# A change to a kernel

A Trainium2 kernel in raw Bass. Each change is traced through the code before it is run; then its result is given, and at the end why.

## The inputs

From the reference program:

~~~python
kernel_name = 'mk_conv_attn_hybrid_d2_conv_nchw512_r4_e19f9f'
~~~

The reference program's inputs, by name, type and shape:

~~~text
x: float32 [16, 128, 16, 16]
L0_conv_Wq: float32 [128, 128, 3, 3]
L0_conv_Wk: float32 [128, 128, 3, 3]
L0_conv_Wv: float32 [128, 128, 3, 3]
L0_conv_Wc: float32 [128, 128, 3, 3]
L0_conv_gamma: float32 [128]
L0_conv_beta: float32 [128]
L1_attn_wq_s: float32 [128, 128]
L1_attn_wk_s: float32 [128, 128]
L1_attn_wv_r: float32 [128, 32]
L1_attn_wq_r: float32 [128, 128]
L1_attn_wk_ret: float32 [16, 16]
L1_attn_w_out: float32 [128, 128]
L1_ffn_Wg: float32 [128, 8]
L1_ffn_W1: float32 [8, 128, 512]
L1_ffn_W2: float32 [8, 512, 128]
~~~

## The kernel

This version passes the check below. Parts that the changes do not touch are left out, as marked.

~~~python
from contextlib import ExitStack
import concourse.bass as bass
from concourse import mybir
F32 = mybir.dt.float32
F32R = mybir.dt.float32r
I32 = mybir.dt.int32
U32 = mybir.dt.uint32
ALU = mybir.AluOpType
ACT = mybir.ActivationFunctionType
AX = mybir.AxisListType
P = 128
NI, HW = 16, 16
PIX = HW * HW
TOK = NI * PIX
PAD = HW + 2
CH = 512
NCH = TOK // CH
G = CH // P
TAPS = [(dy, dx) for dy in range(3) for dx in range(3)]
NEG = -1.0e30
EPS = 1e-5
def f32(ap):
    return ap.bitcast(F32)
def need(eng, semaphore, count):
    if not isinstance(count, int) or count > 0:
        eng.wait_ge(semaphore, count)
def split_product(pe, out, w_h, w_l, x_h, x_l, start, stop):
    pe.matmul(out, w_h, x_h, start=start, stop=False)
    pe.matmul(out, w_h, x_l, start=False, stop=False)
    return pe.matmul(out, w_l, x_h, start=False, stop=stop)
def conv_attention(nc, sb, sem, bank, pad_h, pad_l, resid, virt, ident, wc_h, wc_l, x_chwn, x_cnhw,
                   w_qkv, w_c, stats, ones, power, ret_blocks, late_loads, d_wkretT):
    scale = float(P) ** -0.5
    with ExitStack() as ctx:
        x_raw = sb("x_raw", [P, HW, HW * NI], where=ctx)
        w_raw = sb("w_raw", [P, 4, 9, P], where=ctx)
        w_h = sb("w_h", [P, 3, 9, P], F32R, ctx)
        w_l = sb("w_l", [P, 3, 9, P], F32R, ctx)
        qkv = sb("qkv", [P, 3, CH], where=ctx)
        mask = sb("mask", [P, P], where=ctx)
        scores = sb("scores", [P, G, P], where=ctx)
        expd = sb("expd", [P, G, P], where=ctx)
        probs = sb("probs", [P, G, P], where=ctx)
        probs_t = sb("probs_t", [P, G, P], where=ctx)
        v_tok = sb("v_tok", [P, G, P], where=ctx)
        row_max = sb("row_max", [P, G], where=ctx)
# ... lines 47 to 53 stand in the diff
        ident_zeroed = sem("ident_zeroed")
        ident_ready = sem("ident_ready")
        mask_steps = sem("mask_steps")
        x_high = sem("x_high")
        x_ready = sem("x_ready")
        w_high = sem("w_high")
        w_ready = sem("w_ready")
        conv_done = [sem(f"conv_{n}_done") for n in "qkv"]
        conv_copied = [sem(f"conv_{n}_copied") for n in "qkv"]
        a_scores = sem("a_scores")
        v_turned = sem("v_turned")
        v_tok_ready = sem("v_tok_ready")
        masked = sem("masked")
        maxed = sem("maxed")
        shifted = sem("shifted")
        a_exp = sem("a_exp")
        summed = sem("summed")
        inverted = sem("inverted")
        probs_ready = sem("probs_ready")
        probs_turned = sem("probs_turned")
        probs_t_ready = sem("probs_t_ready")
        a_out = sem("a_out")
        virt_ready = sem("virt_ready")
        ps_conv, ps_s, ps_vt, ps_pt, ps_o = bank[0:3], bank[3], bank[4], bank[5], bank[6]
        grid_h = pad_h[:, :].rearrange("p (h c) -> p h c", h=PAD)
        grid_l = pad_l[:, :].rearrange("p (h c) -> p h c", h=PAD)
# ... lines 80 to 93 stand in the diff
            sp.wait_ge(blocks_zeroed, 1)
            for row in range(0, P, 16):
                sp.dma_start(ret_blocks[row:row + 16, row:row + 16], d_wkretT).then_inc(late_loaded, 16)
            sp.wait_ge(late_loaded, 16 * (1 + len(late_loads) + 8))
        @block.gpsimd
        def _(pool):
            for grid in (grid_h, grid_l):
                pool.memset(f32(grid[:, 0:PAD:PAD - 1, :]), 0.0).then_inc(border_zeroed, 1)
                columns = grid[:, 1:PAD - 1, :].rearrange("p h (c n) -> p h c n", n=NI)
                pool.memset(f32(columns[:, :, 0:PAD:PAD - 1, :]), 0.0).then_inc(border_zeroed, 1)
            pool.memset(ident[:, :], 0.0).then_inc(ident_zeroed, 1)
            pool.memset(ret_blocks[:, :], 0.0).then_inc(blocks_zeroed, 1)
            pool.memset(power[:, :], -0.5)
            pool.memset(ones[:, :], 1.0 / P)
            pool.memset(mask[:, :], 0.0).then_inc(mask_steps, 1)
            pool.wait_ge(ident_zeroed, 1)
            pool.affine_select(out=ident[:, :], in_=ident[:, :], compare_op=ALU.not_equal, fill=1.0, base=0,
                               pattern=[[-1, P]], channel_multiplier=1).then_inc(ident_ready, 1)
            blocks = mask[:, :].rearrange("p (b n) -> p b n", n=NI)
            pool.wait_ge(mask_steps, 1)
            pool.affine_select(out=blocks, in_=blocks, compare_op=ALU.is_ge, fill=NEG, base=0,
                               pattern=[[-NI, P // NI], [0, NI]], channel_multiplier=1).then_inc(mask_steps, 1)
            pool.wait_ge(mask_steps, 2)
            pool.affine_select(out=blocks, in_=blocks, compare_op=ALU.is_ge, fill=NEG, base=NI - 1,
                               pattern=[[NI, P // NI], [0, NI]], channel_multiplier=-1).then_inc(mask_steps, 1)
        def rows(grid, i):
# ... lines 120 to 129 stand in the diff
            weight_high(0)
# ... lines 131 to 141 stand in the diff
                need(act, v_turned, c)
                nc.scalar.activation(qkv[:, j, :], ps_conv[j][:, :], ACT.Copy).then_inc(conv_copied[j], 1)
            def exponent(c):
                act.wait_ge(shifted, c + 1)
                need(act, probs_ready, c)
                nc.scalar.activation(expd[:, :, :], scores[:, :, :], ACT.Exp, scale=scale).then_inc(a_exp, 1)
            def turn_probs(c):
                act.wait_ge(probs_turned, c + 1)
                need(act, a_out, c)
                nc.scalar.activation(probs_t[:, :, :], ps_pt[:, :].rearrange("p (g n) -> p g n", g=G),
                                     ACT.Copy).then_inc(probs_t_ready, 1)
            for j in range(3):
                copies(0, j)
            def step(c):
                exponent(c)
                copies(c + 1, 0)
                turn_probs(c)
                copies(c + 1, 1)
                copies(c + 1, 2)
            step(0)
            with act.Fori(1, NCH - 1) as c:
                step(c)
            exponent(NCH - 1)
# ... lines 165 to 174 stand in the diff
                                        ALU.subtract).then_inc(x_ready, count)
            weight_low(0)
# ... lines 177 to 188 stand in the diff
                need(dve, a_out, c)
                nc.vector.tensor_copy(v_tok[:, :, :], ps_vt[:, :].rearrange("p (g n) -> p g n", g=G)
                                      ).then_inc(v_tok_ready, 1)
            def softmax(c):
                dve.wait_ge(a_scores, c + 1)
                need(dve, a_exp, c)
                nc.vector.tensor_tensor(scores[:, :, :], ps_s[:, :].rearrange("p (g n) -> p g n", g=G),
                                        mask[:, :].unsqueeze(1).broadcast_to([P, G, P]), ALU.add
                                        ).then_inc(masked, 1)
                dve.wait_ge(masked, c + 1)
                nc.vector.tensor_reduce(row_max[:, :], scores[:, :, :], AX.X, ALU.max).then_inc(maxed, 1)
                dve.wait_ge(maxed, c + 1)
                nc.vector.tensor_tensor(scores[:, :, :], scores[:, :, :],
                                        row_max[:, :].unsqueeze(2).broadcast_to([P, G, P]), ALU.subtract
                                        ).then_inc(shifted, 1)
                turn_v(c)
                dve.wait_ge(a_exp, c + 1)
                nc.vector.tensor_reduce(row_sum[:, :], expd[:, :, :], AX.X, ALU.add).then_inc(summed, 1)
                dve.wait_ge(summed, c + 1)
                nc.vector.reciprocal(row_inv[:, :], row_sum[:, :]).then_inc(inverted, 1)
                dve.wait_ge(inverted, c + 1)
                need(dve, probs_turned, c)
                nc.vector.tensor_tensor(probs[:, :, :], expd[:, :, :],
                                        row_inv[:, :].unsqueeze(2).broadcast_to([P, G, P]), ALU.mult
                                        ).then_inc(probs_ready, 1)
            def store_virt(c):
                dve.wait_ge(a_out, c + 1)
                dst = virt[:, :, bass.ds(2 * c, 2), :]
                nc.vector.tensor_copy(dst, ps_o[:, :].rearrange("p (h w n) -> p n h w", h=2, w=HW)
                                      ).then_inc(virt_ready, 1)
                dve.wait_ge(virt_ready, c + 1)
                for n in range(NI):
                    nc.vector.bn_stats(stats[:, n, bass.ds(c, 1)].rearrange("p c s -> p (c s)"),
                                       virt[:, n, bass.ds(2 * c, 2)].rearrange("p h w -> p (h w)"))
            softmax(0)
            store_virt(0)
            with dve.Fori(1, NCH) as c:
                softmax(c)
                store_virt(c)
        @block.tensor
        def _(pe):
            def convolve(c, j):
# ... lines 231 to 236 stand in the diff
                                         grid_l[:, bass.ds(2 * c + dy, 2), span], t == 0, t == 8)
                last.then_inc(conv_done[j], 1)
            def score(c):
                pe.wait_ge(conv_copied[0], c + 1)
                pe.wait_ge(conv_copied[1], c + 1)
                need(pe, masked, c)
                for g in range(G):
                    part = slice(g * P, (g + 1) * P)
                    last = pe.matmul(ps_s[:, part], qkv[:, 0, part], qkv[:, 1, part], start=True, stop=True)
                last.then_inc(a_scores, 1)
                pe.wait_ge(conv_copied[2], c + 1)
                need(pe, v_tok_ready, c)
                for g in range(G):
                    part = slice(g * P, (g + 1) * P)
                    last = pe.transpose(ps_vt[:, part], qkv[:, 2, part], ident[:, :])
                last.then_inc(v_turned, 1)
            def turn(c):
                pe.wait_ge(probs_ready, c + 1)
                need(pe, probs_t_ready, c)
                for g in range(G):
                    last = pe.transpose(ps_pt[:, g * P:(g + 1) * P], probs[:, g, :], ident[:, :])
                last.then_inc(probs_turned, 1)
            def attend(c):
                pe.wait_ge(probs_t_ready, c + 1)
                pe.wait_ge(v_tok_ready, c + 1)
                need(pe, virt_ready, c)
                for g in range(G):
                    last = pe.matmul(ps_o[:, g * P:(g + 1) * P], v_tok[:, g, :], probs_t[:, g, :],
                                     start=True, stop=True)
# ... lines 266 to 273 stand in the diff
                convolve(c + 1, 0)
                turn(c)
                convolve(c + 1, 1)
                attend(c)
                convolve(c + 1, 2)
            step(0)
            with pe.Fori(1, NCH - 1) as c:
                step(c)
            score(NCH - 1)
            turn(NCH - 1)
            attend(NCH - 1)
def image_norm(nc, sb, sem, bank, pad_h, pad_l, stats, gb, ones, power, norm_a, norm_b):
    with ExitStack() as ctx:
        chan = sb("chan", [P, NI, 2], where=ctx)
        off = sb("off", [P, NI], where=ctx)
        spread = sb("spread", [P, NI], where=ctx)
        mu = sb("mu", [P, NI], where=ctx)
        var = sb("var", [P, NI], where=ctx)
        border2_zeroed = sem("border2_zeroed")
        chan_done = sem("chan_done")
        mean_summed = sem("mean_summed")
        b_steps = sem("b_steps")
        var_summed = sem("var_summed")
        rstd_done = sem("rstd_done")
        block = ctx.enter_context(nc.Block())
        @block.gpsimd
        def _(pool):
            for pad in (pad_h, pad_l):
                grid = pad[:, :].rearrange("p (n h w) -> p n h w", n=NI, h=PAD)
                pool.memset(f32(grid[:, :, 0:PAD:PAD - 1, :]), 0.0).then_inc(border2_zeroed, 1)
                pool.memset(f32(grid[:, :, 1:PAD - 1, 0:PAD:PAD - 1]), 0.0).then_inc(border2_zeroed, 1)
            pool.wait_ge(b_steps, 4)
            pool.tensor_tensor(norm_a[:, :], var[:, :], power[:, :], ALU.pow).then_inc(rstd_done, 1)
        @block.vector
        def _(dve):
            for n in range(NI):
                nc.vector.bn_aggr(chan[:, n, :], stats[:, n].rearrange("p c s -> p (c s)")).then_inc(chan_done, 1)
            dve.wait_ge(mean_summed, 1)
            nc.vector.tensor_copy(mu[:, :], bank[0][:, 0:NI]).then_inc(b_steps, 1)
            dve.wait_ge(b_steps, 1)
            nc.vector.tensor_tensor(off[:, :], chan[:, :, 0], mu[:, :], ALU.subtract).then_inc(b_steps, 1)
            dve.wait_ge(b_steps, 2)
            nc.vector.tensor_tensor(spread[:, :], off[:, :], off[:, :], ALU.mult).then_inc(b_steps, 1)
            dve.wait_ge(b_steps, 3)
            nc.vector.tensor_tensor(off[:, :], spread[:, :], chan[:, :, 1], ALU.add).then_inc(var_summed, 1)
            dve.wait_ge(var_summed, 2)
            nc.vector.tensor_scalar(var[:, :], bank[1][:, 0:NI], EPS, None, ALU.add).then_inc(b_steps, 1)
            dve.wait_ge(rstd_done, 1)
            nc.vector.tensor_scalar(norm_a[:, :], norm_a[:, :], gb[:, 0:1], None, ALU.mult).then_inc(b_steps, 1)
            dve.wait_ge(b_steps, 5)
            nc.vector.tensor_tensor(off[:, :], mu[:, :], norm_a[:, :], ALU.mult).then_inc(b_steps, 1)
            dve.wait_ge(b_steps, 6)
            nc.vector.tensor_scalar(norm_b[:, :], off[:, :], -1.0, gb[:, 1:2], ALU.mult, ALU.add).then_inc(b_steps, 1)
        @block.tensor
        def _(pe):
            pe.wait_ge(chan_done, NI)
            pe.matmul(bank[0][:, 0:NI], ones[:, :], chan[:, :, 0], start=True, stop=True).then_inc(mean_summed, 1)
            pe.wait_ge(var_summed, 1)
            pe.matmul(bank[1][:, 0:NI], ones[:, :], off[:, :], start=True, stop=True).then_inc(var_summed, 1)
def token_attention(nc, sb, sem, bank, pad_h, pad_l, resid, virt, z2_h, z2_l, logits, ident, wc_h, wc_l, norm_a,
                    norm_b, power, wq, wk, wvr, wqr_t, ret_blocks, wout, wg, f_w1, f_w2, qk_rows):
    S, D = 8, 16
    NP = S // 2
    NR = 160
    RV = 34
    RVW = 96
    with ExitStack() as ctx:
        t_chunk = sb("t_chunk", [P, CH], where=ctx)
        z_tok = sb("z_tok", [P, G, P], where=ctx)
        zt = sb("zt", [P, CH], where=ctx)
        zt_h = sb("zt_h", [P, CH], F32R, ctx)
        zt_l = sb("zt_l", [P, CH], F32R, ctx)
        wq_h = sb("wq_h", [P, P], F32R, ctx)
        wq_l = sb("wq_l", [P, P], F32R, ctx)
        wk_h = sb("wk_h", [P, P], F32R, ctx)
        wk_l = sb("wk_l", [P, P], F32R, ctx)
        w_tok = sb("w_tok", [P, NR], where=ctx)
        qk = sb("qk", [P, 4, CH], F32R, ctx)
        k_h, k_l, q_h, q_l = (qk[:, n] for n in range(4))
        q_stack = sb("q_stack", [P, 2, NP, CH], F32R, ctx)
# ... lines 354 to 441 left out
        def tail_norm(g):
            return 2 * g + 3 if not isinstance(g, int) or g < NCH - 2 else NCH + g
# ... lines 444 to 448 left out
        def _(sp):
            def stack(g, ring):
                def bounce(first, signal):
                    sp.dma_start(qk_rows[bass.ds(g, 1), first:first + 2].rearrange("g n c t -> c (g n) t"),
                                 f32(qk[:, first:first + 2, :])).then_inc(signal, 16)
                def fill_k(b):
                    at = slice(b * PIX, (b + 1) * PIX)
                    for slot, n in enumerate((0, 0, 1)):
                        src = qk_rows[bass.ds(g, 1), n, :, at].rearrange("g (p a r) t -> a r (g p) t", p=NP, a=2)
                        for a in range(2):
                            row = 32 * slot + D * a
                            sp.dma_start(f32(k_stack[row:row + D, ring, a:S:2, at]), src[a]).then_inc(stacked[b], 16)
                def fill_q(b):
                    at = slice(b * PIX, (b + 1) * PIX)
                    for slot, n in enumerate((2, 3, 2)):
                        src = qk_rows[bass.ds(g, 1), n, :, at].rearrange("g (p r) t -> r (g p) t", p=NP)
                        sp.dma_start(f32(q_stack[32 * slot:32 * slot + 32, ring, :, at]), src
                                     ).then_inc(stacked[b], 16)
                sp.wait_ge(k_ready, g + 1)
                bounce(0, k_bounced)
                sp.wait_ge(q_ready, g + 1)
                bounce(2, q_bounced)
                sp.wait_ge(k_bounced, 16 * (g + 1))
                fill_k(0)
                sp.wait_ge(q_bounced, 16 * (g + 1))
# ... lines 474 to 476 left out
            sp.wait_ge(stack_init, 2)
            stack(0, 0)
            stack(1, 1)
            with sp.Fori(1, NCH // 2) as pair:
                stack(2 * pair, 0)
                stack(2 * pair + 1, 1)
            sp.wait_ge(tok_done, 2 * NCH)
            sp.wait_ge(t_kept, NCH)
            for n in range(EW):
                if n >= len(staging):
                    sp.wait_ge(ew_split, 2 * (n - len(staging) + 1))
                src = f_w1[:, n] if n < 8 else f_w2[:, n - 8].rearrange("p f o -> p (f o)")
                sp.dma_start(staging[n % 3], src).then_inc(ew_loaded[n % 3], 16)
        @block.gpsimd
        def _(pool):
# ... lines 492 to 508 left out
            def low_z2(g, norms):
                pool.wait_ge(ln_power, norms)
                pool.wait_ge(z2_steps, 2 * g + 2)
                pool.tensor_tensor(chunk(z2_l, g), z2_f[:, :], f32(chunk(z2_h, g)), ALU.subtract
# ... lines 513 to 521 left out
            def split_block(n):
                high, low = ew_h[:, n * CH:(n + 1) * CH], ew_l[:, n * CH:(n + 1) * CH]
                pool.wait_ge(ew_loaded[n % 3], 16 * (n // 3 + 1))
                pool.tensor_copy(high, staging[n % 3]).then_inc(ew_split, 1)
                pool.wait_ge(ew_split, 2 * n + 1)
                pool.tensor_tensor(low, staging[n % 3], f32(high), ALU.subtract).then_inc(ew_split, 1)
# ... lines 528 to 539 left out
        def _(act):
# ... lines 541 to 543 left out
            def high(n):
                act.wait_ge(y_done, n + 1)
                nc.scalar.activation(img_h[:, n, 1:1 + HW, 1:1 + HW], virt[:, n], ACT.Copy).then_inc(y_high, 1)
            def image_pair(pair):
                for n in (2 * pair, 2 * pair + 1):
                    normalise(n)
                for n in (2 * pair, 2 * pair + 1):
                    high(n)
            image_pair(0)
            image_pair(1)
            nc.scalar.activation(wq_h[:, :], wq[:, :], ACT.Copy, scale=float(D) ** -0.5).then_inc(wa_high, 1)
            nc.scalar.activation(wk_h[:, :], wk[:, :], ACT.Copy).then_inc(wa_high, 1)
            for pair in range(2, 6):
                image_pair(pair)
            def keep_t(g):
                act.wait_ge(t_ready, g + 1)
                nc.scalar.activation(chunk(resid, g), t_chunk[:, :], ACT.Copy).then_inc(t_kept, 1)
            def split_zt(g):
                act.wait_ge(z_turned, g + 1)
                nc.scalar.activation(zt[:, :], ps_conv[:, :], ACT.Copy).then_inc(zt_steps, 1)
                act.wait_ge(zt_steps, 2 * g + 1)
                nc.scalar.activation(zt_h[:, :], zt[:, :], ACT.Copy).then_inc(zt_steps, 1)
            def split_k(g):
                need(act, k_bounced, 16 * g)
                act.wait_ge(k_done, g + 1)
                nc.scalar.activation(k_h, ps_conv[:, :], ACT.Copy).then_inc(k_high, 1)
            def split_q(g):
                need(act, q_bounced, 16 * g)
                act.wait_ge(q_done, g + 1)
                nc.scalar.activation(q_h, ps_x[:, :], ACT.Copy).then_inc(q_high, 1)
            def keep_tok(g, half, ring):
                act.wait_ge(tok_done, 2 * g + half + 1)
                need(act, pv_done, 2 * S * (g - 1))
                src = (ps_x, ps_conv)[half][:, 0:2 * NR].rearrange("p (j f) -> p j f", j=2)
                two = slice(2 * half, 2 * half + 2)
                nc.scalar.activation(r_query[:, g, two, :], src[:, :, 0:P], ACT.Copy).then_inc(tok_copied, 1)
                nc.scalar.activation(rvx[:, ring, two, 0:2 * D], src[:, :, P:NR], ACT.Copy).then_inc(tok_copied, 1)
            def place_max(g, b, ring, src=ps_x):
                act.wait_ge(m_turned, 2 * g + b + 1)
                for p in (2, 3):
                    nc.scalar.activation(q_stack[96:100, ring, p, b * PIX:(b + 1) * PIX],
                                         src[32 * p:32 * p + 4, 0:PIX], ACT.Copy).then_inc(m_odd, 1)
# ... lines 586 to 590 left out
            def keep_ret(g, b, half):
                act.wait_ge(pv_done, 2 * S * g + S * b + 4 * half + 4)
                need(act, ret_steps, RS * (2 * g + b - 1))
                nc.scalar.activation(ret[:, b, 4 * half:4 * half + 4].rearrange("p s i f -> p (s i f)"),
                                     ps_pv[half][:, 0:8 * RV], ACT.Copy).then_inc(ret_copied, 1)
# ... lines 596 to 598 left out
            def keep_o(g):
                act.wait_ge(o_turned, g + 1)
                nc.scalar.activation(o_t[:, :], ps_x[:, :], ACT.Copy).then_inc(o_t_ready, 1)
            def keep_t2(g):
                act.wait_ge(t2_ready, g + 1)
                nc.scalar.activation(chunk(resid, g), t2_chunk[:, :], ACT.Copy).then_inc(t2_kept, 1)
            def split_z2(g):
                act.wait_ge(z2_turned, g + 1)
                act.wait_ge(t2_kept, g + 1)
                nc.scalar.activation(z2_f[:, :], ps_conv[:, :], ACT.Copy).then_inc(z2_steps, 1)
                act.wait_ge(z2_steps, 2 * g + 1)
                nc.scalar.activation(chunk(z2_h, g), z2_f[:, :], ACT.Copy).then_inc(z2_steps, 1)
            def keep_logits(g):
                act.wait_ge(routed, g + 1)
                nc.scalar.activation(logits[:, bass.ds(g * G, G), :],
                                     ps_conv[:, 0:G * S].rearrange("p (j e) -> p j e", j=G), ACT.Copy
# ... lines 615 to 679 left out
        def _(dve):
            def low(n):
                dve.wait_ge(y_high, n + 1)
                inside = img_l[:, n, 1:1 + HW, 1:1 + HW]
                nc.vector.tensor_tensor(inside, virt[:, n], f32(img_h[:, n, 1:1 + HW, 1:1 + HW]), ALU.subtract
                                        ).then_inc(y_ready, 1)
            for n in range(4):
                low(n)
            dve.wait_ge(wa_high, 1)
            nc.vector.scalar_tensor_tensor(wq_l[:, :], wq[:, :], float(D) ** -0.5, f32(wq_h[:, :]), ALU.mult,
                                           ALU.subtract).then_inc(wa_ready, 1)
            dve.wait_ge(wa_high, 2)
            nc.vector.tensor_tensor(wk_l[:, :], wk[:, :], f32(wk_h[:, :]), ALU.subtract).then_inc(wa_ready, 1)
            nc.vector.tensor_tensor(w_tok[:, P:P + D], wvr[:, 0:D], wvr[:, D:2 * D], ALU.subtract
# ... lines 694 to 699 left out
            for n in range(4, 12):
                low(n)
            def add_conv(g, src=ps_conv):
# ... lines 703 to 705 left out
                nc.vector.tensor_tensor(t_chunk[:, :], src[:, :], chunk(resid, g), ALU.add).then_inc(t_ready, 1)
            def norm_stats(n, turned, count, src=ps_x):
                dve.wait_ge(turned, count)
                for j in range(G):
                    last = nc.vector.bn_stats(ln_stats[:, j, :], src[:, j * P:(j + 1) * P])
# ... lines 711 to 718 left out
            def normalise(n, dst, src=ps_x):
                dve.wait_ge(ln_power, n + 1)
                for j in range(G):
                    last = nc.vector.tensor_scalar(dst[:, j, :], src[:, j * P:(j + 1) * P], ln_mv[:, j, 0:1],
                                                   ln_rstd[:, j:j + 1], ALU.subtract, ALU.mult)
                last.then_inc(z_ready, 1)
            def low_zt(g):
                dve.wait_ge(zt_steps, 2 * g + 2)
                nc.vector.tensor_tensor(zt_l[:, :], zt[:, :], f32(zt_h[:, :]), ALU.subtract).then_inc(zt_ready, 1)
            def low_k(g):
                dve.wait_ge(k_high, g + 1)
                nc.vector.tensor_tensor(k_l, ps_conv[:, :], f32(k_h), ALU.subtract).then_inc(k_ready, 1)
            def low_q(g):
                dve.wait_ge(q_high, g + 1)
                nc.vector.tensor_tensor(q_l, ps_x[:, :], f32(q_h), ALU.subtract).then_inc(q_ready, 1)
# ... lines 734 to 737 left out
            def split_max(g, b):
                image = 2 * g + b
                high = m_split[:, :, :, 0:4:2].rearrange("p i q a -> p (i q) a")
                low = m_split[:, :, :, 1:4:2].rearrange("p i q a -> p (i q) a")
# ... lines 742 to 745 left out
                nc.vector.tensor_copy(high, minus).then_inc(m_steps, 1)
                dve.wait_ge(m_steps, 3 * image + 2)
                nc.vector.tensor_tensor(low, minus, f32(high), ALU.subtract).then_inc(m_steps, 1)
            def place_max(g, b, ring, src=ps_x):
                dve.wait_ge(m_turned, 2 * g + b + 1)
                for p in (0, 1):
                    nc.vector.tensor_copy(q_stack[96:100, ring, p, b * PIX:(b + 1) * PIX],
                                          src[32 * p:32 * p + 4, 0:PIX]).then_inc(m_even, 1)
# ... lines 754 to 791 left out
            def low_z2(g):
                dve.wait_ge(z2_steps, 2 * g + 2)
                nc.vector.tensor_tensor(chunk(z2_l, g), z2_f[:, :], f32(chunk(z2_h, g)), ALU.subtract
# ... lines 795 to 848 left out
            low(12)
            low(13)
            low_zt(1)
            low(14)
            low(15)
# ... lines 854 to 873 left out
        def _(pe):
            def conv_taps(g, taps, dst=ps_conv):
                if taps[0] == 0:
                    pe.wait_ge(y_ready, 2 * g + 2)
                    if dst is ps_conv:
                        need(pe, tok_copied, 4 * g)
                for t in taps:
                    dy, dx = TAPS[t]
                    part = (slice(None), bass.ds(2 * g, 2), slice(dy, dy + HW), slice(dx, dx + HW))
                    last = split_product(pe, dst[:, :], wc_h[:, t, :], wc_l[:, t, :], img_h[part], img_l[part],
                                         t == 0, t == 8)
                if taps[-1] == 8:
                    last.then_inc(conv_done, 1)
            def turn(dst, src, signal):
                for j in range(G):
                    last = pe.transpose(dst[:, j * P:(j + 1) * P], src[:, j * P:(j + 1) * P], ident[:, :])
# ... lines 890 to 892 left out
            def head_turn(g, dst=ps_x):
                pe.wait_ge(t_ready, g + 1)
                turn(dst, t_chunk, t_turned)
# ... lines 896 to 923 left out
            def turn_max(g, b, dst=ps_x):
                pe.wait_ge(m_steps, 3 * (2 * g + b) + 3)
                for i in range(2):
                    src = f32(m_split[:, i].rearrange("p q c -> p (q c)"))
                    last = pe.transpose(dst[:, i * P:(i + 1) * P], src, ident[:, :])
# ... lines 929 to 969 left out
            def body(g, ring, stage=MIDDLE):
# ... lines 971 to 998 left out
                elif stage == MIDDLE:
                    pe.wait_ge(z_ready, tail_norm(g - 1) + 1)
                elif stage == LAST_BUT_ONE:
# ... lines 1002 to 1070 left out
def experts(nc, sb, sem, bank, pad_h, pad_l, resid, virt, z2_h, z2_l, logits, ident, f_w2, out, w_rows):
    E, FB = 8, 4
    NK = E * FB
# ... lines 1074 to 1076 left out
    with ExitStack() as ctx:
# ... lines 1078 to 1080 left out
        w2 = sb("w2", [P, E - E2, CH], where=ctx)
        w2_h = sb("w2_h", [P, E - E2, CH], F32R, ctx)
        w2_l = sb("w2_l", [P, E - E2, CH], F32R, ctx)
        rank_i = sb("rank_i", [P, E], I32, ctx)
        rank = sb("rank", [P, E], where=ctx)
        hot = sb("hot", [P, 2, NT, E], where=ctx)
        best = sb("best", [P, 2, NT], where=ctx)
        first = sb("first", [P, NT], where=ctx)
        other = sb("other", [P, NT, E], where=ctx)
        gap = sb("gap", [P, NT], where=ctx)
        share = sb("share", [P, 2, NT], where=ctx)
        weight = sb("weight", [P, NT, E], where=ctx)
        weight_chunk = sb("weight_chunk", [P, G, E], where=ctx)
        weight_t = sb("weight_t", [E, CH], where=ctx)
# ... lines 1095 to 1101 left out
        w2_loaded = [sem(f"w2_loaded{e}") for e in range(E - E2)]
# ... lines 1103 to 1117 left out
        down_done = sem("down_done")
        weighed = sem("weighed")
        added = sem("added")
# ... lines 1121 to 1124 left out
        def _(sp):
            for e in range(E - E2):
                sp.dma_start(w2[:, e], f_w2[:, e + E2].rearrange("p f o -> p (f o)")).then_inc(w2_loaded[e], 16)
            def rows_to_dram(g):
                sp.wait_ge(wt_ready, g + 1)
                sp.dma_start(w_rows[bass.ds(g, 1)].rearrange("g e t -> (g e) t"), weight_t[:, :]
                             ).then_inc(rows_out, 16)
            def spread_weights(g, e):
                need(sp, weighed, E * g + e - 1)
                sp.dma_start(w_all[:, e % 2], w_rows[bass.ds(g, 1), e].broadcast_to([P, CH])
                             ).then_inc(spread[e % 2], 16)
            def store(g, slot):
                sp.dma_start(out[:, bass.ds(g * CH, CH)], out_sb[:, slot]).then_inc(stored[slot], 16)
            def body(g, slot, last=False):
                for e in range(E):
                    if e == E - 1 and not last:
                        rows_to_dram(g + 1)
                    spread_weights(g, e)
                if not last:
                    sp.wait_ge(rows_out, 16 * (g + 2))
                if not (isinstance(g, int) and g == 0):
                    store(g - 1, 1 - slot)
            rows_to_dram(0)
            sp.wait_ge(rows_out, 16)
            body(0, 0)
            body(1, 1)
            with sp.Fori(1, NCH // 2 - 1) as pair:
# ... lines 1152 to 1155 left out
            sp.wait_ge(added, E * NCH)
            store(NCH - 1, 1)
            for half in stored:
                sp.wait_ge(half, 16 * NCH // 2)
        @block.gpsimd
        def _(pool):
            def split_w2(e):
# ... lines 1163 to 1165 left out
                pool.tensor_tensor(w2_l[:, e], w2[:, e], f32(w2_h[:, e]), ALU.subtract).then_inc(w2_steps, 1)
            pool.iota(rank_i[:, :], [[-1, E]], base=E, channel_multiplier=0).then_inc(rank_made, 1)
            split_w2(0)
            split_w2(1)
            def add(g, e, slot, turn):
                pool.wait_ge(weighed, E * g + e + 1)
                need(pool, added, E * g + e)
# ... lines 1173 to 1176 left out
            for e in range(E):
                add(0, e, 0, 0)
                if e + 2 < E - E2:
                    split_w2(e + 2)
            for e in range(E):
                add(1, e, 1, 0)
            with pool.Fori(1, NCH // 2) as pair:
                for slot in range(2):
                    for e in range(E):
                        add(2 * pair + slot, e, slot, pair)
        @block.scalar
        def _(act):
            def stage_weights(g):
                need(act, wt_turned, g)
                nc.scalar.activation(weight_chunk[:, :, :], weight[:, bass.ds(g * G, G), :], ACT.Copy
                                     ).then_inc(wt_staged, 1)
            def keep_rows(g):
                act.wait_ge(wt_turned, g + 1)
                need(act, rows_out, 16 * g)
                nc.scalar.activation(weight_t[:, :], ps_t[0:E, :], ACT.Copy).then_inc(wt_ready, 1)
            def silu(g, k):
                act.wait_ge(hidden, NK * g + k + 1)
                need(act, hid_ready, NK * g + k - FB + 1)
                nc.scalar.activation(hid[:, k % FB], ps_h[k % HR][:, :], ACT.Silu
                                     ).then_inc(silu_done, 1)
            def high(g, k):
                act.wait_ge(silu_done, NK * g + k + 1)
                need(act, down_done, NK * g + k - FB + 1)
                nc.scalar.activation(hid_h[:, k % FB], hid[:, k % FB], ACT.Copy).then_inc(hid_high, 1)
            def body(g, slot, start=False, last=False):
                for k in range(NK):
                    silu(g, k)
                    if k % FB:
                        high(g, k - 1)
                    if start and k == 0:
                        act.wait_ge(weights_ready, 1)
                        stage_weights(0)
                    if start and k == 3:
                        keep_rows(0)
                    if k == 8 and not last:
                        stage_weights(g + 1)
                    if k == 20 and not last:
                        keep_rows(g + 1)
            act.wait_ge(choice, 12)
            nc.scalar.activation(share[:, 1, :], gap[:, :], ACT.Exp).then_inc(share_exp, 1)
            body(0, 0, start=True)
            body(1, 1)
            with act.Fori(1, NCH // 2 - 1) as pair:
                body(2 * pair, 0)
                body(2 * pair + 1, 1)
            body(NCH - 2, 0)
            body(NCH - 1, 1, last=True)
        @block.vector
        def _(dve):
            wide = [P, NT, E]
            def step(ins, count):
                ins.then_inc(choice, 1)
                dve.wait_ge(choice, count)
            dve.wait_ge(rank_made, 1)
            step(nc.vector.tensor_copy(rank[:, :], rank_i[:, :]), 1)
            count = 1
            for n, src in ((0, logits), (1, other)):
                top, mark = best[:, n, :], hot[:, n]
                step(nc.vector.tensor_reduce(top, src[:, :, :], AX.X, ALU.max), count + 1)
                step(nc.vector.tensor_tensor(mark, src[:, :, :], top.unsqueeze(2).broadcast_to(wide), ALU.is_equal),
                     count + 2)
                step(nc.vector.tensor_tensor(mark, mark, rank[:, :].unsqueeze(1).broadcast_to(wide), ALU.mult),
                     count + 3)
                step(nc.vector.tensor_reduce(first[:, :], mark, AX.X, ALU.max), count + 4)
                step(nc.vector.tensor_tensor(mark, mark, first[:, :].unsqueeze(2).broadcast_to(wide), ALU.is_equal),
                     count + 5)
                count += 5
                if n == 0:
                    nc.vector.scalar_tensor_tensor(other[:, :, :], mark, NEG, logits[:, :, :], ALU.mult, ALU.add
                                                   ).then_inc(rank_made, 1)
                    dve.wait_ge(rank_made, 2)
            nc.vector.tensor_tensor(gap[:, :], best[:, 1, :], best[:, 0, :], ALU.subtract).then_inc(choice, 1)
            dve.wait_ge(share_exp, 1)
            step(nc.vector.tensor_scalar(first[:, :], share[:, 1, :], 1.0, None, ALU.add), 13)
            step(nc.vector.reciprocal(share[:, 0, :], first[:, :]), 14)
            step(nc.vector.tensor_tensor(share[:, 1, :], share[:, 1, :], share[:, 0, :], ALU.mult), 15)
            for n in range(2):
                step(nc.vector.tensor_tensor(hot[:, n], hot[:, n], share[:, n, :].unsqueeze(2).broadcast_to(wide),
                                             ALU.mult), 16 + n)
            nc.vector.tensor_tensor(weight[:, :, :], hot[:, 0], hot[:, 1], ALU.add).then_inc(weights_ready, 1)
            def low(g, k):
                e, f = k // FB, k % FB
                need(dve, down_done, NK * g + k - FB + 1)
                if f < FB - 1:
                    dve.wait_ge(hid_high, (FB - 1) * (E * g + e) + f + 1)
                else:
                    dve.wait_ge(silu_done, NK * g + k + 1)
                    nc.vector.tensor_copy(hid_h[:, f], hid[:, f]).then_inc(hid_last_high, 1)
                    dve.wait_ge(hid_last_high, E * g + e + 1)
                nc.vector.tensor_tensor(hid_l[:, f], hid[:, f], f32(hid_h[:, f]), ALU.subtract
                                        ).then_inc(hid_ready, 1)
            def weigh(g, e):
                dve.wait_ge(down_done, NK * g + FB * e + FB)
                dve.wait_ge(spread[e % 2], 16 * (E // 2 * g + e // 2 + 1))
                need(dve, added, E * g + e - 1)
                nc.vector.tensor_tensor(part[:, e % 2], ps_y[e % 2][:, :], w_all[:, e % 2], ALU.mult
                                        ).then_inc(weighed, 1)
            def body(g, slot, start=False, last=False):
# ... lines 1280 to 1288 stand in the diff
            with dve.Fori(1, NCH // 2 - 1) as pair:
                body(2 * pair, 0)
                body(2 * pair + 1, 1)
            body(NCH - 2, 0)
            body(NCH - 1, 1, last=True)
            weigh(NCH - 1, E - 1)
        @block.tensor
        def _(pe):
            def turn_weights(g):
                pe.wait_ge(wt_staged, g + 1)
                need(pe, wt_ready, g)
                for j in range(G):
                    last = pe.transpose(ps_t[0:E, j * P:(j + 1) * P], weight_chunk[:, j, :], ident[:, :])
                last.then_inc(wt_turned, 1)
            def up(g, k):
                e, f = k // FB, k % FB
                need(pe, silu_done, NK * g + k - HR + 1)
                at = (slice(None), bass.ds(g * CH, CH))
                w = slice(f * P, (f + 1) * P)
                split_product(pe, ps_h[k % HR][:, :], ew_h[:, e, w], ew_l[:, e, w], z2_h[at], z2_l[at], True, True
                              ).then_inc(hidden, 1)
            def down(g, k):
                e, f = k // FB, k % FB
                if isinstance(g, int) and g == 0 and f == 0 and e >= E2:
                    pe.wait_ge(w2_steps, 2 * (e - E2) + 2)
                high, low = (ew_h[:, E + e], ew_l[:, E + e]) if e < E2 else (w2_h[:, e - E2], w2_l[:, e - E2])
                w = slice(f * P, (f + 1) * P)
                if f == 0:
                    need(pe, weighed, E * g + e - 1)
                pe.wait_ge(hid_ready, NK * g + k + 1)
                split_product(pe, ps_y[e % 2][:, :], high[:, w], low[:, w], hid_h[:, f], hid_l[:, f],
                              f == 0, f == FB - 1).then_inc(down_done, 1)
            def body(g, slot, last=False):
                for k in range(NK):
                    if k + LEAD < NK:
                        up(g, k + LEAD)
                    elif not last:
                        up(g + 1, k + LEAD - NK)
                    if isinstance(g, int) and g == 0 and k == 0:
                        turn_weights(0)
                    down(g, k)
                    if k == 12 and not last:
                        turn_weights(g + 1)
            for k in range(LEAD):
                up(0, k)
            body(0, 0)
            body(1, 1)
            with pe.Fori(1, NCH // 2 - 1) as pair:
                body(2 * pair, 0)
                body(2 * pair + 1, 1)
            body(NCH - 2, 0)
            body(NCH - 1, 1, last=True)
def mixed_kernel(nc, x_chwn, x_cnhw, w_qkv, w_c, gamma, beta, wqs, wks, wvr_d, wqrT, wkretT, wout_d,
                 wg_d, f_w1, f_w2, out, qk_rows, w_rows):
    with ExitStack() as ctx:
        def sb(name, shape, dt=F32, where=ctx):
            return where.enter_context(nc.sbuf_tensor(name, shape, dt))
        def sem(name):
            return ctx.enter_context(nc.semaphore(name))
        bank = [ctx.enter_context(nc.psum_tensor(f"bank{i}", [P, CH], F32)) for i in range(8)]
        resid = sb("resid", [P, TOK])
        wc_h = sb("wc_h", [P, 9, P], F32R)
        wc_l = sb("wc_l", [P, 9, P], F32R)
        ident = sb("ident", [P, P])
        ones = sb("ones", [P, P])
        norm_a = sb("norm_a", [P, NI])
        norm_b = sb("norm_b", [P, NI])
        pad_h = sb("pad_h", [P, PAD * PAD * NI], F32R)
        pad_l = sb("pad_l", [P, PAD * PAD * NI], F32R)
        virt = sb("virt", [P, NI, HW, HW])
        gb = sb("gb", [P, 2])
        power = sb("power", [P, NI])
        wq = sb("wq", [P, P])
        wk = sb("wk", [P, P])
        wvr = sb("wvr", [P, 32])
        wqr_t = sb("wqr_t", [P, P])
        ret_blocks = sb("ret_blocks", [P, P])
        wout = sb("wout", [P, P])
        wg = sb("wg", [P, 8])
        late_loads = [(gb[:, 0:1], gamma), (gb[:, 1:2], beta), (wq[:, :], wqs), (wk[:, :], wks), (wvr[:, :], wvr_d),
                      (wqr_t[:, :], wqrT), (wout[:, :], wout_d), (wg[:, :], wg_d)]
        with ExitStack() as early:
            stats = sb("stats", [P, NI, NCH, 6], where=early)
            conv_attention(nc, sb, sem, bank, pad_h, pad_l, resid, virt, ident, wc_h, wc_l, x_chwn, x_cnhw,
                           w_qkv, w_c, stats, ones, power, ret_blocks, late_loads, wkretT)
# ... lines 1374 to 1377 left out
        token_attention(nc, sb, sem, bank, pad_h, pad_l, resid, virt, z2_h, z2_l, logits, ident, wc_h, wc_l, norm_a,
                        norm_b, power, wq, wk, wvr, wqr_t, ret_blocks, wout, wg, f_w1, f_w2, qk_rows)
        experts(nc, sb, sem, bank, pad_h, pad_l, resid, virt, z2_h, z2_l, logits, ident, f_w2, out, w_rows)
_INS = ["x_chwn", "x_cnhw", "w_qkv", "w_c", "gamma", "beta", "wqs", "wks", "wvr", "wqrT", "wkretT", "wout", "wg",
        "w1", "w2"]
def kernel(x, L0_conv_Wq, L0_conv_Wk, L0_conv_Wv, L0_conv_Wc, L0_conv_gamma, L0_conv_beta, L1_attn_wq_s,
# ... lines 1384 to 1387 left out
    def taps(w):
        return np.asarray(w).transpose(1, 2, 3, 0).reshape(P, 9, P)
    x, w1, w2 = np.asarray(x), np.asarray(L1_ffn_W1), np.asarray(L1_ffn_W2)
    laid = [
        x.transpose(1, 2, 3, 0).reshape(P, HW, HW * NI), x.transpose(1, 0, 2, 3).reshape(P, TOK),
        np.stack([taps(w) for w in (L0_conv_Wq, L0_conv_Wk, L0_conv_Wv)], axis=1), taps(L0_conv_Wc),
# ... lines 1394 to 1409 left out
~~~

## The check

Each version is built for the chip and then run in the instruction-level simulator with its race detector on. The run must end, and the outputs must be finite and agree with the reference within bounds. A version can fail by a data race, a semaphore race, a deadlock, NaN or inf, wrong values, a read of memory that it has not written, or a refusal by the build. The simulator fills memory that was never written with NaN and refuses most reads of bytes that still belong to an earlier tile.

## Change 1, to the kernel above

~~~diff
--- before.py
+++ after.py
@@ -47,7 +47,8 @@
         row_sum = sb("row_sum", [P, G], where=ctx)
         row_inv = sb("row_inv", [P, G], where=ctx)
         x_loaded = [sem(f"x_loaded{i}") for i in range(4)]
-        w_loaded = [sem(f"w_loaded{i}") for i in range(4)]
+        pieces = [(0, slice(0, 3)), (0, slice(3, 9)), (1, slice(0, 9)), (2, slice(0, 9)), (3, slice(0, 9))]
+        w_loaded = [sem(f"w_loaded{i}") for i in range(len(pieces))]
         late_loaded = sem("late_loaded")
         border_zeroed = sem("border_zeroed")
         blocks_zeroed = sem("blocks_zeroed")
@@ -80,14 +81,16 @@
         block = ctx.enter_context(nc.Block())
         @block.sync
         def _(sp):
-            sp.dma_start(w_raw[:, 0], w_qkv[:, 0]).then_inc(w_loaded[0], 16)
+            def load_weights(piece):
+                n, taps = pieces[piece]
+                src = w_qkv[:, n, taps] if n < 3 else w_c
+                sp.dma_start(w_raw[:, n, taps], src).then_inc(w_loaded[piece], 16)
+            load_weights(0)
             for i in range(4):
                 sp.dma_start(x_raw[:, 4 * i:4 * i + 4], x_chwn[:, 4 * i:4 * i + 4]).then_inc(x_loaded[i], 16)
-                if i == 0:
-                    sp.dma_start(w_raw[:, 1], w_qkv[:, 1]).then_inc(w_loaded[1], 16)
-                if i == 1:
-                    sp.dma_start(w_raw[:, 2], w_qkv[:, 2]).then_inc(w_loaded[2], 16)
-            sp.dma_start(w_raw[:, 3], w_c).then_inc(w_loaded[3], 16)
+                if i < 3:
+                    load_weights(i + 1)
+            load_weights(4)
             sp.dma_start(resid[:, :], x_cnhw).then_inc(late_loaded, 16)
             for dst, src in late_loads:
                 sp.dma_start(dst, src).then_inc(late_loaded, 16)
@@ -120,10 +123,11 @@
             return grid[:, 2 * i + 1:2 * i + 3, NI:NI + HW * NI]
         @block.scalar
         def _(act):
-            def weight_high(n):
-                act.wait_ge(w_loaded[n], 16)
-                dst = w_h[:, n] if n < 3 else wc_h[:, :, :]
-                nc.scalar.activation(dst, w_raw[:, n], ACT.Copy).then_inc(w_high, 1)
+            def weight_high(piece):
+                n, taps = pieces[piece]
+                act.wait_ge(w_loaded[piece], 16)
+                dst = w_h[:, n, taps] if n < 3 else wc_h[:, :, :]
+                nc.scalar.activation(dst, w_raw[:, n, taps], ACT.Copy).then_inc(w_high, 1)
             def x_half(i):
                 act.wait_ge(x_loaded[i // 2], 16)
                 nc.scalar.activation(rows(grid_h, i), x_raw[:, 2 * i:2 * i + 2], ACT.Copy).then_inc(x_high, 1)
@@ -131,11 +135,12 @@
             x_half(0)
             x_half(1)
             weight_high(1)
+            weight_high(2)
             x_half(2)
-            weight_high(2)
+            weight_high(3)
             for i in range(3, NCH):
                 x_half(i)
-            weight_high(3)
+            weight_high(4)
             def copies(c, j):
                 act.wait_ge(conv_done[j], c + 1)
                 need(act, a_scores, c)
@@ -165,10 +170,11 @@
             turn_probs(NCH - 1)
         @block.vector
         def _(dve):
-            def weight_low(n):
-                dve.wait_ge(w_high, n + 1)
-                high, low = (w_h[:, n], w_l[:, n]) if n < 3 else (wc_h[:, :, :], wc_l[:, :, :])
-                nc.vector.tensor_tensor(low, w_raw[:, n], f32(high), ALU.subtract).then_inc(w_ready, 1)
+            def weight_low(piece):
+                n, taps = pieces[piece]
+                dve.wait_ge(w_high, piece + 1)
+                high, low = (w_h[:, n, taps], w_l[:, n, taps]) if n < 3 else (wc_h[:, :, :], wc_l[:, :, :])
+                nc.vector.tensor_tensor(low, w_raw[:, n, taps], f32(high), ALU.subtract).then_inc(w_ready, 1)
             def x_low(i, count=1):
                 dve.wait_ge(x_high, i + 1)
                 nc.vector.tensor_tensor(rows(grid_l, i), x_raw[:, 2 * i:2 * i + 2], f32(rows(grid_h, i)),
@@ -177,12 +183,13 @@
             x_low(0)
             x_low(1)
             weight_low(1)
+            weight_low(2)
             x_low(2)
-            weight_low(2)
+            weight_low(3)
             for i in range(3, NCH - 1):
                 x_low(i)
             x_low(NCH - 1, 2)
-            weight_low(3)
+            weight_low(4)
             dve.wait_ge(mask_steps, 3)
             def turn_v(c):
                 dve.wait_ge(v_turned, c + 1)
@@ -231,6 +238,8 @@
                 pe.wait_ge(x_ready, c + 2)
                 need(pe, conv_copied[j], c)
                 for t, (dy, dx) in enumerate(TAPS):
+                    if isinstance(c, int) and c == 0 and t == 3 * (j == 0):
+                        pe.wait_ge(w_ready, j + 2)
                     span = slice(dx * NI, (dx + HW) * NI)
                     last = split_product(pe, ps_conv[j][:, :], w_h[:, j, t, :], w_l[:, j, t, :],
                                          grid_h[:, bass.ds(2 * c + dy, 2), span],
@@ -266,8 +275,8 @@
                 last.then_inc(a_out, 1)
             pe.wait_ge(border_zeroed, 4)
             pe.wait_ge(ident_ready, 1)
+            pe.wait_ge(w_ready, 1)
             for j in range(3):
-                pe.wait_ge(w_ready, j + 1)
                 convolve(0, j)
             def step(c):
                 score(c)
@@ -1280,9 +1289,9 @@
                 for k in range(NK):
                     e, f = k // FB, k % FB
                     low(g, k)
-                    if f == 2 and e:
+                    if (f == 2 and e and not (last and e == E - 1)) or (last and k == NK - 1):
                         weigh(g, e - 1)
-                    elif f == 2 and not start:
+                    elif f == 2 and not e and not start:
                         weigh(g - 1, E - 1)
             body(0, 0, start=True)
             body(1, 1)
~~~

### Trace

1. The hunks, in order.
 - Hunk 1: adds `pieces` (five entries) and makes `w_loaded` five semaphores instead of four.
 - Hunk 2: the SP loads go by piece, in the order piece 0, x0, piece 1, x1, piece 2, x2, piece 3, x3, piece 4. It touches `w_raw`, `w_qkv`, `w_c` and `w_loaded`.
 - Hunks 3 and 4: ACT `weight_high(piece)` writes `w_h[:, n, taps]` or `wc_h` and increments `w_high`. There are five calls now.
 - Hunks 5 and 6: DVE `weight_low(piece)` writes `w_l` or `wc_l` and increments `w_ready`. There are five calls.
 - Hunk 7: PE `convolve` gets a wait on `w_ready` inside the tap loop for c = 0.
 - Hunk 8: PE waits `w_ready` 1 once, and the per-j wait is removed.
 - Hunk 9: in `experts`, the DVE moves one `weigh` of the last chunk. It touches `ps_y`, `w_all`, `part` and `weighed`.

2. Pieces and shapes. Piece 0 is n=0 taps 0..2, piece 1 is n=0 taps 3..8, and pieces 2, 3, 4 are n=1, 2, 3 with all taps. `w_raw` is [P, 4, 9, P], so `w_raw[:, 0, 0:3]` is [P, 3, P] and `w_qkv[:, 0, 0:3]` is the same shape, because the host stacks taps of [P, 9, P] on axis 1. For n=3, `w_raw[:, 3, 0:9]` is [P, 9, P] against `w_c`, laid as `taps(...)`, also [P, 9, P]. The union of the pieces covers all 36 tap slots once, so no byte of `w_raw` is left unwritten. The last dimension stays contiguous. The host function also named `taps` is in another scope.

3. DMA completion. Is any semaphore shared by two loads in flight? Each piece has its own `w_loaded[piece]` and the wait is 16. The Trainium skill's DMA page says only the full 16 means landed and that one semaphore per transfer is safe. The x loads keep `x_loaded[i]`. Closed by `.then_inc(w_loaded[piece], 16)`.

4. Semaphore count. One more is added. The printed `conv_attention` list comes to 39 with it and `image_norm` has 6. The names in the other two phases are partly left out, so the total cannot be formed. The skill's limit is 256, and one more is unlikely to cross it.

5. ACT order. `weight_high(0)` gives w_high=1, then x_half(0), x_half(1) (both wait `x_loaded[0]`), `weight_high(1)` gives 2, `weight_high(2)` gives 3, x_half(2), `weight_high(3)` gives 4, x_half(3..7), `weight_high(4)` gives 5. DVE: `weight_low(0)` waits 1, x_low(0), x_low(1), `weight_low(1)` waits 2, `weight_low(2)` waits 3, x_low(2), `weight_low(3)` waits 4, the rest of x, `weight_low(4)` waits 5. `w_high` is raised by ACT alone, a strict FIFO engine, so count n+1 means piece n. The two orders agree, and neither engine waits on PE here, so no cycle forms. The operands are SBUF only, and `f32(high)` views the same bytes ACT just wrote.

6. PE waits. Does each tap's weight exist before its first matmul? `w_ready` is raised only by the DVE, in piece order.
 - Before everything: `pe.wait_ge(w_ready, 1)`, so piece 0 is ready.
 - j=0, c=0: t=0, 1, 2 read `w_h[:, 0, 0..2]` and `w_l` likewise, which is piece 0. At t=3, `t == 3 * (j == 0)` holds and PE waits `w_ready` 2, which is piece 1. Taps 3..8 follow.
 - j=1: `3 * False` is 0, so at t=0 the wait is 3, which is piece 2.
 - j=2: at t=0 the wait is 4, which is piece 3.
 The wait stands before `split_product` in the loop body, so it precedes the read. Later calls, c=1 in `step(0)` and register c in `Fori`, skip it, but PE has already passed `w_ready` 4.

7. Partial writes while PE reads. ACT may write `w_h[:, 0, 3:9]` and DVE `w_l[:, 0, 3:9]` while PE reads taps 0..2. Per partition these are bytes 0..1535 against 1536..4607 of the n=0 block, which are disjoint. The ACT write of piece 1 comes before the DVE's piece 1 through `w_high`, and PE sees it through `w_ready` 2, so the chain covers both `w_h` and `w_l`.

8. A stall inside an accumulation group: can anything touch `ps_conv[0]` between t=2 and t=3? `copies(0, 0)` waits `conv_done[0]` 1, raised by the final matmul only. The other matmuls issued meanwhile are none, since PE itself waits. The written bits remain as `start` at t=0 left them.

9. The wait at t=3 needs DVE `weight_low(1)`, which follows x_low(1) and needs only ACT and loads. The x wait `x_ready` 2 of chunk 0 is unchanged and comes before it in the DVE order as well. There is no cycle. `wc_h` and `wc_l` have no reader on PE in this block and are written before DVE and ACT leave it.

10. Hunk 9, which calls occur. With E=8, FB=4, NK=32:
 - Start body: e=0 f=2, the first clause is false (e=0) and the second is false by `not start`. For e=1..7, `weigh(0, 0..6)`.
 - Middle body: e=0 f=2 gives `weigh(g-1, 7)`. Then `weigh(g, 0..6)`. Identical to before.
 - Last body g=7: e=0 f=2 gives `weigh(6, 7)`, e=1..6 gives `weigh(7, 0..5)`. At e=7, f=2 (k=30) the first clause is false, and the `elif` has `not e` false, so nothing stray runs. At k=31 `last and k == NK - 1` gives `weigh(7, 6)`. After the body, `weigh(NCH - 1, E - 1)`. All 64 occur once and in order, so `weighed` counts keep their meaning.

11. Deadlock from the delay? `weigh(7, 6)` now follows `low(7, 30)` and `low(7, 31)`. What do those need?
 - `low(7, 31)` needs `down_done` 224+28, which is `down(7, 27)`, and `silu_done` 224+32.
 - `silu(7, 31)` needs `hid_ready` 224+28, raised by `low(7, 27)`, and `hidden` 256 from `up`, which waits on `silu_done` only.
 - `low(7, 30)` needs `high(7, 30)`, which follows silu 31 on ACT and waits `down_done` 224+27. All are available.
 - `down(7, 28)`, with f=0, needs `weighed` 56+6=62, which is weigh(7, 5), issued at k=26.
 - SP `spread_weights(7, 7)` needs `weighed` 62 too.
 Nothing before `weigh(7, 6)` needs `weighed` 63, so no cycle.

12. Data under the moved read. `weigh(7, 6)` reads `ps_y[0]` and `w_all[:, 0]`. PE in e=7 writes `ps_y[1]`, and no later write to `ps_y[0]` exists. `w_all[:, 0]` was last loaded by spread(7, 6), awaited as 16·(28+3+1)=512, and no later load goes there. `part[:, 0]` was read by add(7, 4), covered by `added` 61. Its neighbours on the DVE, `low(7, 31)` before and `weigh(7, 7)` after, share no bytes with it: weigh(7, 7) writes `part[:, 1]`.

13. Weighing. All counts agree, every new piece has its own load semaphore, and the moved `weigh` keeps order and buffers. The riskiest new access is PE's read of `w_h[:, 0, 3]` and `w_l[:, 0, 3]`, closed by `pe.wait_ge(w_ready, j + 2)` at t=3. The forecast is a pass.

Verdict before the run: it passes the check (chance of passing: 95 in 100).

### Result

The version passed the check.

## Why change 1 passed

A near version failed with a data race:

~~~text
PsumBankConflict: PSUM bank conflict (core 0): DVE READ(bank6) and the earlier PE WRITE(bank6) both use PSUM bank 6, partitions 0-31, and nothing orders them: the earlier instruction is PE instruction #3893 and engine DVE is only synchronized with PE instructions through #3884.
Prior Instruction I-10119 :  PE Matmult out=[dt.float32@bank6_set:[[512, 128], [1, 512]]] in=[dt.float32r@hid_h_set+512:[[2048, 128], [1, 512]], dt.float32r@w2_l_set+2688:[[3072, 128], [1, 128]]] start_tensor_calc=False stop_tensor_calc=False tile_size=(128, 128) tile_position=(0, 0)  update:S[down_done]++1
[cut]
~~~

From that version to this one:

~~~diff
--- before.py
+++ after.py
@@ -1292,5 +1292,5 @@
                     if (f == 2 and e and not (last and e == E - 1)) or (last and k == NK - 1):
                         weigh(g, e - 1)
-                    elif f == 2 and not start:
+                    elif f == 2 and not e and not start:
                         weigh(g - 1, E - 1)
             body(0, 0, start=True)
~~~

The easiest place to break was the moved `weigh` in `experts`. In the last body, at e=7 and f=2 (k=30), the first clause is false because of `not (last and e == E - 1)`, so control falls to the `elif`. There `not e` keeps the DVE from issuing `weigh(g - 1, E - 1)` again.

The near version lacks only that term, so it repeats `weigh(6, 7)`. Its wait, `down_done` 224, was met long before, yet it reads `ps_y[1]` while PE accumulates expert 7 there. The message shows this. The prior matmul reads `hid_h_set+512` (f=1) and `w2_l_set+2688`, which is 5·512+128: the sixth staged expert, f=1. That is the third product of `down(7, 29)`, writing bank6 with no order against the DVE read. The rule comes from the message: both use one bank and nothing orders them. The Trainium skill's PSUM page calls such overlap of two engines a collision error on the chip; not run there.

With `not e`, `weigh(7, 6)` runs at k=31 on `ps_y[0]`, and `weigh(7, 7)` waits `down_done` 256. The split weight load holds by `pe.wait_ge(w_ready, j + 2)`: tap 3 of the first convolution waits for count 2.

The trace in hindsight. The forecast was right. Step 10 decided it: at e=7, f=2 of the last body "the `elif` has `not e` false, so nothing stray runs", which is exactly what the near version breaks. Steps 11 and 12 recount correctly: `weighed` 62 for `down(7, 28)`, 16·32=512 for the spread, `added` 61. Steps 5 to 8 close the piecewise weights.

Step 13 ranks the tap 3 read as the riskiest; the near run shows the `elif` guard was another sharp edge, already covered by step 10. Step 4 rests partly on left-out semaphore names, and the passing build settles that doubt. The pass also agrees with the no-cycle findings of steps 9 and 11.

To carry over. When a condition on an `if` branch is narrowed to move one call, enumerate the iterations it now rejects and check that the following `elif` does not catch them. A repeated PSUM read there can have its semaphore wait already met while PE writes the bank.
